# A change to a kernel

A Trainium2 kernel in Tile for eight cores. Each change is traced through the code before it is run; then its result is given, and at the end why.

## The inputs

From the reference program:

~~~python
kernel_name = 'mk_decoder_preln_d1_seqx_r2_f0b5b6'
~~~

The reference program's inputs, by name, type and shape, before any split over the cores:

~~~text
x: bfloat16 [2, 2048, 512]
ctx_1024: bfloat16 [2, 77, 512]
L0_attn_W_q: bfloat16 [512, 512]
L0_attn_W_k: bfloat16 [512, 512]
L0_attn_W_v: bfloat16 [512, 512]
L0_attn_W_o: bfloat16 [512, 512]
L0_ffn_weights: bfloat16 [512, 512]
L0_ffn_scale: bfloat16 [512]
L0_ffn_bias: bfloat16 [512]
~~~

## The kernel

This version passes the check below. Parts that the changes do not touch are left out, as marked.

~~~python
import ml_dtypes
import numpy as np
import concourse.bass as bass
from concourse import mybir
B, S, D, H, DK, FC = 2, 2048, 512, 16, 32, 77
# ... lines 6 to 14 stand in the diff
        "x": ("core_a", None, None),
        "ctx_1024": ("core_a", None, None),
        "L0_attn_W_q": heads,
        "L0_attn_W_k": heads,
        "L0_attn_W_v": heads,
    }
def _tables():
    inv = 1.0 / 10000.0 ** (np.arange(0, DK, 2, dtype=np.float32) / DK)
# ... lines 23 to 29 left out
class Clock:
    LAT = 0.2
# ... lines 32 to 34 left out
    def op(self, eng, cost, ready=0.0):
        start = max(self.t[eng], ready + self.LAT)
        self.t[eng] = start + cost
        return self.t[eng]
    def pe(self, cols, mode, ready=0.0):
        start = max(self.t["pe"] + (0.11 if mode != self.mode else 0.0), ready + self.LAT)
        self.mode = mode
        self.t["pe"] = start + cols / 1950.0
        return self.t["pe"]
def kernel(tc, ins, outs):
    nc = tc.nc
    bf, f32, f16 = mybir.dt.bfloat16, mybir.dt.float32, mybir.dt.float16
# ... lines 47 to 50 left out
    ck = Clock()
# ... lines 52 to 59 left out
    tok0 = nc.sync.snap((pid_sp % 4) * 128)
    tok0s = nc.sync.snap((pid_sp % 4) * 64)
    with (
        tc.manual_schedule(engines={ET.PE, ET.Activation, ET.DVE, ET.Pool, ET.SP}),
        tc.sbuf_pool(name="const", bufs=1) as cp,
        tc.sbuf_pool(name="xin", bufs=2) as xp,
# ... lines 66 to 76 stand in the diff
        cmat = cp.tile([128, 256], bf, name="cmat")
        ident, pswap = cmat[:, 0:128], cmat[:, 128:256]
        wraw = {nm: cp.tile([128, 512], bf, name=f"w{nm}") for nm in ("q", "k", "v")}
        A_.preload_act_table_set("natural_log_exp_and_others")
        def load_w(nm):
            nc.sync.dma_start(out=wraw[nm][:], in_=ins[f"L0_attn_W_{nm}"][:, :])
        for n in range(4):
            nc.sync.dma_start(out=xg[0][:, n, :], in_=x[0, n * 128 : (n + 1) * 128, :])
            if n == 0:
                nc.sync.dma_start(out=cmat[:], in_=cst_d[:, :])
        load_w("q")
        load_w("k")
        nc.sync.dma_start(out=rope[0][:], in_=rope_d[0])
        load_w("v")
        for grp in range(1, 4):
            nc.sync.dma_start(
                out=xg[grp][:],
                in_=x[0, grp * 512 : (grp + 1) * 512, :].rearrange("(n p) d -> p n d", p=128),
            )
            nc.sync.dma_start(out=rope[grp][:], in_=rope_d[grp])
        wo_raw = cp.tile([128, 4, 512], bf, name="wo_raw")
        nc.sync.dma_start(out=wo_raw[:], in_=ins["L0_attn_W_o"][:, :].rearrange("(n p) d -> p n d", p=128))
        wf_raw = cp.tile([128, 4, 512], bf, name="wf_raw")
        nc.sync.dma_start(out=wf_raw[:], in_=ins["L0_ffn_weights"][:, :].rearrange("(n p) d -> p n d", p=128))
        ctx_sb = cp.tile([FC, 512], bf, name="ctx_sb")
        nc.sync.dma_start(out=ctx_sb[:], in_=ctx[0, :, :])
        fscale = cp.tile([128, 4], bf, name="fscale")
        with nc.allow_non_contiguous_dma("small per-row scale"):
            nc.sync.dma_start(out=fscale[:], in_=ins["L0_ffn_scale"][:].rearrange("(n p) -> p n", p=128))
# ... lines 106 to 112 stand in the diff
            nc.sync.dma_start(out=t[:], in_=x[0, bass.ds(off + grp * 512 + qo, n), :])
            xown.append(t)
        dummy = cp.tile([128, 512], bf, name="dummy")
        V_.memset(dummy[:], 0.5)
        epsc = cp.tile([128, 1], f32, name="epsc")
        V_.memset(epsc[:], EPS)
        ones = cp.tile([128, 32], bf, name="ones")
# ... lines 120 to 140 stand in the diff
        rs = [cp.tile([128, 4], f32, name=f"rs{grp}") for grp in range(4)]
        def stats(grp, lo, hi):
            st = wp.tile([128, 2, 6], f32, name="st")
            for n in range(lo, hi):
# ... lines 145 to 171 stand in the diff
                V_.tensor_scalar(t[:], xg[grp][:, n, :], mv[grp][:, n, 0:1], rs[grp][:, n : n + 1], ALU.subtract, ALU.mult)
            else:
                G_.tensor_scalar(t[:], xg[grp][:, n, :], rs[grp][:, n : n + 1], nb[grp][:, n : n + 1], ALU.mult, ALU.add)
            xh[grp, n] = t
        def neg_mean_rstd(grp, lo, hi):
            G_.tensor_tensor(out=nb[grp][:, lo:hi], in0=mv[grp][:, lo:hi, 0], in1=rs[grp][:, lo:hi], op=ALU.mult)
            G_.tensor_scalar(nb[grp][:, lo:hi], nb[grp][:, lo:hi], -1.0, 0.0, ALU.mult, ALU.add)
        def group_rstd(grp, lo, hi):
            ve = wp.tile([128, 4], f32, name="ve")
# ... lines 181 to 283 stand in the diff
            yield e, 512
            p2 = mps.tile([128, 512], f32, name="m")
            T_.matmul(p2[:], pswap, ps[:], start=True, stop=True)
# ... lines 287 to 365 stand in the diff
                yield 0.0, 512
                ps = mps.tile([128, 4, 128], bf, name="m")
                for m in range(4):
                    T_.transpose(ps[:, m, :], wo_raw[:, m, g * 128 : (g + 1) * 128], ident)
                ck.pe(512, "f")
                evac_t(woT[:, g, :], ps[:].rearrange("p a b -> p (a b)"), 512)
            late["woT"] = woT
        def wf_task():
            sg = bp.tile([128, 4, 512], bf, name="xg")
            sm = cp.tile([128, 4], f32, name="sgm")
            fs = cp.tile([128, 4], f32, name="fs32")
            V_.tensor_copy(fs[:], fscale[:])
            for n in range(4):
                V_.tensor_scalar(sg[:, n, :], wf_raw[:, n, :], 0.0, 2.0, ALU.is_ge, ALU.mult)
                ck.op("dve", 0.33)
                if n % 2:
                    yield ck.t["dve"], 0
            for n in range(4):
                V_.tensor_reduce(out=sm[:, n : n + 1], in_=sg[:, n, :], axis=mybir.AxisListType.X, op=ALU.add)
                ck.op("dve", 0.65)
                yield ck.t["dve"], 0
            V_.tensor_scalar(sm[:], sm[:], 1.0 / 512.0, None, ALU.mult)
            for n in range(4):
                V_.tensor_scalar(sg[:, n, :], sg[:, n, :], sm[:, n : n + 1], fs[:, n : n + 1], ALU.subtract, ALU.mult)
                e = ck.op("dve", 0.33)
                if n % 2:
                    yield ck.t["dve"], 0
            wfT = bp.tile([128, 4, 512], bf, name="xg")
            for dt in range(4):
                yield e, 512
                ps = mps.tile([128, 4, 128], bf, name="m")
                for n in range(4):
                    T_.transpose(ps[:, n, :], sg[:, n, dt * 128 : (dt + 1) * 128], ident)
                ck.pe(512, "f")
                evac_t(wfT[:, dt, :], ps[:].rearrange("p a b -> p (a b)"), 512)
            late["wfT"] = wfT
        def ctx_task():
            cm = cp.tile([FC, 1], f32, name="cm")
            cc = w1.tile([FC, 512], bf, name="cc")
            V_.tensor_reduce(out=cm[:], in_=ctx_sb[:], axis=mybir.AxisListType.X, op=ALU.add)
            V_.tensor_scalar(cm[:], cm[:], 1.0 / 512.0, None, ALU.mult)
            V_.tensor_scalar(cc[:], ctx_sb[:], cm[:, 0:1], None, ALU.subtract)
            yield ck.op("dve", 1.2), 512
            cT = cp.tile([128, 4, FC], bf, name="cT")
            ps = mps.tile([128, 4, 128], bf, name="m")
            for dt in range(4):
                T_.transpose(ps[:, dt, 0:FC], cc[:, dt * 128 : (dt + 1) * 128], ident[0:FC, 0:FC])
# ... lines 413 to 418 stand in the diff
            m = wp.tile([128, 2], f32, name="lmv")
            V_.bn_aggr(m[:n], st[:n])
            e = ck.op("dve", 0.75)
            r = wp.tile([128, 1], f32, name="lrs")
            ve = wp.tile([128, 1], f32, name="lve")
            G_.tensor_scalar(ve[:n], m[:n, 1:2], 1.0, EPS, ALU.mult, ALU.add)
# ... lines 425 to 431 stand in the diff
            xt = wp.tile([128, 4, 128], bf, name="lxt")
            if final:
# ... lines 434 to 453 stand in the diff
            if final:
                A_.activation(x1[:n], wo[:n], AF.Copy)
                r, er = row_rstd(wo[:n], n)
# ... lines 457 to 483 stand in the diff
                e = ck.op("act", 0.15, e)
                V_.tensor_scalar(u[:n], u[:n], 1.0, None, ALU.add)
# ... lines 486 to 502 stand in the diff
            if final:
                A_.activation(x2[:n], op[:n], AF.Copy)
                r, er = row_rstd(op[:n], n)
# ... lines 506 to 530 stand in the diff
                cc.wait_inc(cc.sems[0], 16, acquire=[ev[:]])
# ... lines 532 to 582 stand in the diff
                if new:
                    active.append(a)
# ... lines 585 to 692 stand in the diff
~~~

## The check

Each version is built for the chip and then run in the instruction-level simulator with its race detector on. The run must end, and the outputs must be finite and agree with the reference within bounds. A version can fail by a data race, a semaphore race, a deadlock, NaN or inf, wrong values, a read of memory that it has not written, or a refusal by the build. The simulator fills memory that was never written with NaN and refuses most reads of bytes that still belong to an earlier tile. Tile gives a tile its slot at its first write; tiles of one tag take their slots in the order in which the code first writes them, while other ready work may be reordered; a deadlock over slots is found when the kernel is built.

## Change 1, to the kernel above

~~~diff
--- before.py
+++ after.py
@@ -6,9 +6,13 @@
 EPS = 1e-5
 GELU_A = 0.044715
 GELU_C = 1.5957691216057308
-NPT = 18
-CHUNKS = ((0, 0, 512), (1, 0, 512), (2, 0, 512), (3, 0, 256), (3, 256, 256))
-LAST = len(CHUNKS) - 1
+NPT = 14
+NQ = 256
+XCH = ((0, 0, 512), (1, 0, 512), (2, 0, 512), (3, 0, 256), (3, 256, 256))
+OWNER = {0: (0, 0), 1: (0, 256), 2: (1, 0), 3: (1, 256), 4: (2, 0), 5: (2, 256), 6: (3, 0), 7: (4, 0)}
+LAST = len(XCH) - 1
+BLOCKS = [(0, (0, 1)), (1, (0, 1)), (0, (2, 3)), (1, (2, 3)), (2, (0, 1, 2, 3)), (3, (0, 1, 2, 3))]
+BLOCKS += [(c, (4, 5)) for c in range(4)] + [(c, (6, 7)) for c in range(4)] + [(c, tuple(range(8))) for c in range(4, 8)]
 def input_shard_spec():
     heads = (("core_b", "hbm"), None)
     return {
@@ -66,11 +70,13 @@
         tc.sbuf_pool(name="work", bufs=2) as wp,
         tc.sbuf_pool(name="once", bufs=1) as w1,
         tc.sbuf_pool(name="big", bufs=4) as bp,
+        tc.sbuf_pool(name="od", bufs=2) as odp,
         tc.sbuf_pool(name="pt", bufs=NPT) as pp,
-        tc.psum_pool(name="sps", bufs=2) as sps,
         tc.psum_pool(name="ops", bufs=1) as ops,
-        tc.psum_pool(name="mps", bufs=2) as mps,
+        tc.psum_pool(name="mps", bufs=1) as mps,
     ):
+        sps_pool = tc.psum_pool(name="sps", bufs=2)
+        sps = sps_pool.__enter__()
         V_, A_, G_, T_ = nc.vector, nc.scalar, nc.gpsimd, nc.tensor
         xg = [bp.tile([128, 4, 512], bf, name="xg") for grp in range(4)]
         rope = [cp.tile([128, 2, 512], f16, name=f"rope{grp}") for grp in range(4)]
@@ -106,7 +112,7 @@
         biasb = cp.tile([128, 512], bf, name="biasb")
         nc.sync.dma_start(out=biasb[:], in_=ins["L0_ffn_bias"][:].unsqueeze(0).to_broadcast([128, 512]))
         xown = []
-        for j, (grp, qo, nq) in enumerate(CHUNKS):
+        for j, (grp, qo, nq) in enumerate(XCH):
             n = nq // 4
             t = cp.tile([n, 512], bf, name=f"xown{j}")
             off = tok0 if n == 128 else tok0s
@@ -120,21 +126,14 @@
         V_.memset(ones[:], 1.0)
         neghalf = cp.tile([128, 4], f32, name="neghalf")
         G_.memset(neghalf[:], -0.5)
-        masks, zero1 = [], cp.tile([128, 1], f32, name="zero1")
-        G_.memset(zero1[:], 0.0)
-        for m in range(2):
-            t = cp.tile([128, 1], f32, name=f"mask{m}")
-            for r in range(4):
-                G_.memset(t[32 * r : 32 * r + 32, :], 1.0 if r % 2 == m else 0.0)
-            masks.append(t)
-        wtile = ops.tile([128, 2, 512], f32, name="O")
+        wtile = ops.tile([128, 2, NQ], f32, name="O")
         def warm(n):
             for _ in range(n):
-                T_.matmul(wtile[:, 0, :], dummy[:, 0:128], dummy[:], start=True, stop=True)
+                T_.matmul(wtile[:].rearrange("p a b -> p (a b)"), dummy[:, 0:128], dummy[:], start=True, stop=True)
         warm(8)
         xT = [cp.tile([128, 4, 512], bf, name=f"xT{grp}") for grp in range(4)]
         KT = [cp.tile([128, 512], bf, name=f"K{g}") for g in range(4)]
-        QZ = [[cp.tile([128, 512], bf, name=f"Q{p}_{g}") for p in range(2)] for g in range(4)]
+        QT = [cp.tile([128, 512], bf, name=f"Q{g}") for g in range(4)]
         V = [cp.tile([128, 4, 128], bf, name=f"V{grp}") for grp in range(4)]
         mv = [cp.tile([128, 4, 2], f32, name=f"mv{grp}") for grp in range(4)]
         nb = [cp.tile([128, 4], f32, name=f"nb{grp}") for grp in range(4)]
@@ -145,27 +144,20 @@
                 V_.bn_stats(st[:, n - lo, :], xg[grp][:, n, :])
             for n in range(lo, hi):
                 V_.bn_aggr(mv[grp][:, n, :], st[:, n - lo, :])
-        def masked(eng, dst, src, m, sl=slice(0, 512)):
-            eng.tensor_scalar(dst[:, sl], src, masks[m][:, 0:1], zero1[:, 0:1], ALU.mult, ALU.add)
         wT = {}
         def wtrans(nm):
-            if nm == "v":
-                ps = mps.tile([128, 4, 128], bf, name="m")
-                for dt in range(4):
-                    T_.transpose(ps[:, dt, :], wraw[nm][:, dt * 128 : (dt + 1) * 128], ident)
-                t = cp.tile([128, 4, 128], bf, name="wTv")
-            else:
-                ps = sps.tile([128, 4, 256], f32, name="s")
-                for dt in range(4):
-                    T_.matmul(ps[:, dt, :], wraw[nm][:, dt * 128 : (dt + 1) * 128], cmat[:], start=True, stop=True)
-                t = cp.tile([128, 4, 256], bf, name=f"wT{nm}")
-            wT[nm] = t
-            return ps, t
+            ps = sps.tile([128, 3, 512], f32, name="s")
+            v = ps[:, 0:2, :].rearrange("p a b -> p (a b)").rearrange("p (d n) -> p d n", n=256)
+            for dt in range(4):
+                T_.matmul(v[:, dt, :], wraw[nm][:, dt * 128 : (dt + 1) * 128], cmat[:], start=True, stop=True)
+            wT[nm] = cp.tile([128, 4, 256], bf, name=f"wT{nm}")
+            return v, wT[nm]
         def ln_exp(grp, lo, hi):
             lv = wp.tile([128, 4], f32, name="lv")
             A_.activation(lv[:, lo:hi], mv[grp][:, lo:hi, 1], AF.Ln, bias=epsc[:, 0:1])
             A_.activation(rs[grp][:, lo:hi], lv[:, lo:hi], AF.Exp, scale=-0.5)
         xh = {}
+        st23 = cp.tile([128, 2, 6], f32, name="st23")
         def normalise_x(eng, grp, n):
             t = wp.tile([128, 512], bf, name=f"xh{n % 2}")
             if eng is V_:
@@ -181,103 +173,73 @@
             G_.tensor_scalar(ve[:, lo:hi], mv[grp][:, lo:hi, 1], 1.0, EPS, ALU.mult, ALU.add)
             G_.tensor_tensor(out=rs[grp][:, lo:hi], in0=ve[:, lo:hi], in1=neghalf[:, lo:hi], op=ALU.pow)
             neg_mean_rstd(grp, lo, hi)
-        def xtrans(grp, n):
-            ps = mps.tile([128, 4, 128], bf, name="m")
-            for dt in range(4):
-                T_.transpose(ps[:, dt, :], xh[grp, n][:, dt * 128 : (dt + 1) * 128], ident)
-            return ps
-        def evac_x(eng, ps, grp, n):
-            dst = xT[grp][:, :, n * 128 : (n + 1) * 128]
-            if eng is A_:
-                A_.activation(dst, ps[:], AF.Copy)
-            else:
-                V_.tensor_copy(dst, ps[:])
-        stats(0, 0, 2)
-        stats(0, 2, 4)
-        psq, tq = wtrans("q")
-        warm(2)
-        psk, tk = wtrans("k")
-        warm(3)
-        ln_exp(0, 0, 2)
-        ln_exp(0, 2, 4)
-        for n in range(3):
-            normalise_x(V_, 0, n)
-        neg_mean_rstd(0, 3, 4)
-        normalise_x(G_, 0, 3)
-        A_.activation(tq[:], psq[:], AF.Copy)
-        A_.activation(tk[:], psk[:], AF.Copy)
-        for n in range(2):
-            evac_x(V_, xtrans(0, n), 0, n)
-            warm(1)
-        for n in range(2, 4):
-            evac_x(A_, xtrans(0, n), 0, n)
-        asum = cp.tile([128, 2, 2], f32, name="asum")
-        junk = w1.tile([128, 512], f32, name="lr")
-        def act_stats(grp, n):
-            A_.activation(junk[:], xg[grp][:, n, :], AF.Copy, accum_out=asum[:, 0, n : n + 1])
-            A_.activation(junk[:], xg[grp][:, n, :], AF.Square, accum_out=asum[:, 1, n : n + 1])
-        def finish_act_stats(grp):
-            mean, var = mv[grp][:, 0:2, 0], mv[grp][:, 0:2, 1]
-            V_.tensor_scalar(mean, asum[:, 0, :], 1.0 / 512.0, None, ALU.mult)
-            msq = wp.tile([128, 2], f32, name="msq")
-            V_.tensor_tensor(out=msq[:], in0=mean, in1=mean, op=ALU.mult)
-            V_.scalar_tensor_tensor(out=var, in0=asum[:, 1, :], scalar=1.0 / 512.0, in1=msq[:], op0=ALU.mult, op1=ALU.subtract)
-        def rope_add(grp, t, dst, sl, o=0):
-            n = sl.stop - sl.start
+        def rope_add(grp, t, dst, sl):
             r = wp.tile([128, 2, 256], bf, name="tt")
-            V_.tensor_tensor(out=r[:, :, :n], in0=t[:, :, sl.start - o : sl.stop - o], in1=rope[grp][:, :, sl], op=ALU.mult)
-            V_.tensor_tensor(out=dst[:, sl], in0=r[:, 0, :n], in1=r[:, 1, :n], op=ALU.add)
-        def rot0(nm, t, sl, o=0):
+            V_.tensor_tensor(out=r[:], in0=t, in1=rope[grp][:, :, sl], op=ALU.mult)
+            V_.tensor_tensor(out=dst[:, sl], in0=r[:, 0, :], in1=r[:, 1, :], op=ALU.add)
+        def project(nm, t, grp, sl):
             for half in range(2):
                 for dt in range(4):
-                    T_.matmul(
-                        t[:, half, sl.start - o : sl.stop - o], wT[nm][:, dt, half * 128 : half * 128 + 128], xT[0][:, dt, sl],
-                        start=dt == 0, stop=dt == 3,
-                    )
-        def mask_q(sl):
-            masked(G_, QZ[0][1], qf[:, sl], 1, sl)
-            A_.activation(QZ[0][0][:, sl], qf[:, sl], AF.Copy, scale=masks[0][:, 0:1])
+                    T_.matmul(t[:, half, :], wT[nm][:, dt, half * 128 : half * 128 + 128], xT[grp][:, dt, sl], start=dt == 0, stop=dt == 3)
+        def bank(t, i):
+            return t[:, i, :].rearrange("p (a b) -> p a b", a=2)
         ha, hb = slice(0, 256), slice(256, 512)
-        k0, k1, k2 = slice(0, 128), slice(128, 384), slice(384, 512)
-        qa = sps.tile([128, 2, 512], f32, name="s")
-        qb = sps.tile([128, 2, 512], f32, name="s")
-        qf = wp.tile([128, 512], bf, name="qkf")
-        rot0("q", qa, ha)
-        stats(1, 2, 3)
-        rope_add(0, qa, qf, ha)
-        psv, tv = wtrans("v")
-        act_stats(1, 0)
-        mask_q(ha)
-        act_stats(1, 1)
-        rot0("q", qb, hb)
-        pk0 = mps.tile([128, 2, 128], f32, name="m")
-        rot0("k", pk0, k0)
-        V_.tensor_copy(tv[:], psv[:])
-        rope_add(0, qb, qf, hb)
-        mask_q(hb)
-        rope_add(0, pk0, KT[0], k0)
-        pk1 = mps.tile([128, 2, 256], f32, name="m")
-        rot0("k", pk1, k1, 128)
-        finish_act_stats(1)
-        ln_exp(1, 0, 2)
-        stats(1, 3, 4)
-        rope_add(0, pk1, KT[0], k1, 128)
-        group_rstd(1, 2, 4)
-        ck.t.update(pe=0.0, act=0.0, dve=1.8, pool=1.8)
-        k_ready = [0.0, 1.5] + [1e9] * 6
-        q_ready = [0.0, 1e9, 1e9, 1e9]
+        stats(0, 0, 2)
+        ln_exp(0, 0, 2)
+        psq, tq = wtrans("q")
+        warm(1)
+        psk, tk = wtrans("k")
+        V_.bn_stats(st23[:, 0, :], xg[0][:, 2, :])
+        normalise_x(V_, 0, 0)
+        normalise_x(V_, 0, 1)
+        A_.activation(tq[:], psq, AF.Copy)
+        A_.activation(tk[:], psk, AF.Copy)
+        x01 = mps.tile([128, 2, 4, 128], bf, name="m")
+        warm(1)
+        for n in range(2):
+            for dt in range(4):
+                T_.transpose(x01[:, n, dt, :], xh[0, n][:, dt * 128 : (dt + 1) * 128], ident)
+        warm(2)
+        V_.bn_stats(st23[:, 1, :], xg[0][:, 3, :])
+        for n in range(2):
+            V_.tensor_copy(xT[0][:, :, n * 128 : (n + 1) * 128], x01[:, n, :, :])
+        for n in range(2):
+            V_.bn_aggr(mv[0][:, 2 + n, :], st23[:, n, :])
+        group_rstd(0, 2, 4)
+        t2 = sps.tile([128, 3, 512], f32, name="s")
+        t3 = sps.tile([128, 3, 512], f32, name="s")
+        project("q", bank(t2, 0), 0, ha)
+        normalise_x(V_, 0, 2)
+        normalise_x(V_, 0, 3)
+        rope_add(0, bank(t2, 0), QT[0], ha)
+        project("k", bank(t3, 0), 0, ha)
+        for n in range(2):
+            tx = (t2, t3)[n][:, 2, :].rearrange("p (a b) -> p a b", a=4)
+            for dt in range(4):
+                T_.matmul(tx[:, dt, :], xh[0, 2 + n][:, dt * 128 : (dt + 1) * 128], ident, start=True, stop=True)
+            A_.activation(xT[0][:, :, (2 + n) * 128 : (3 + n) * 128], tx, AF.Copy)
+        rope_add(0, bank(t3, 0), KT[0], ha)
+        stats(1, 0, 2)
+        group_rstd(1, 0, 2)
+        ck.t.update(pe=0.0, act=0.0, dve=1.5, pool=1.5)
+        k_ready = [0.0] + [1e9] * 7
+        q_ready = [0.0] + [1e9] * 7
         v_ready = [1e9] * 8
-        s_ready = [0.0, 0.0, 0.0, 1.8] + [1e9] * 4
-        def rotary(nm, grp):
+        s_ready = [0.0, 0.0, 2.5] + [1e9] * 5
+        psum = {"free": 0.0}
+        def evac(cost, e):
+            psum["free"] = ck.op("dve", cost, e)
+            return psum["free"]
+        def rotary_q(grp):
             p1 = mps.tile([128, 512], f32, name="m")
             for dt in range(4):
                 if dt == 2:
-                    yield 0.0, 1024
-                T_.matmul(p1[:], wT[nm][:, dt, 0:128], xT[grp][:, dt, :], start=dt == 0, stop=dt == 3)
+                    yield 0.0, 1024, "hold"
+                T_.matmul(p1[:], wT["q"][:, dt, 0:128], xT[grp][:, dt, :], start=dt == 0, stop=dt == 3)
                 e = ck.pe(512, "f")
             ps = wp.tile([128, 512], bf, name="p1s")
             V_.tensor_copy(ps[:], p1[:])
-            e = ck.op("dve", 0.65, e)
+            e = evac(0.65, e)
             t1 = wp.tile([128, 512], bf, name="t1")
             V_.tensor_tensor(out=t1[:], in0=ps[:], in1=rope[grp][:, 0, :], op=ALU.mult)
             ck.op("dve", 0.4)
@@ -287,79 +249,98 @@
             e = ck.pe(512, "f", e)
             t2 = wp.tile([128, 512], bf, name="t2")
             V_.tensor_tensor(out=t2[:], in0=p2[:], in1=rope[grp][:, 1, :], op=ALU.mult)
-            e = ck.op("dve", 0.65, e)
-            full = wp.tile([128, 512], bf, name="qkf")
-            V_.tensor_tensor(out=full[:], in0=t1[:], in1=t2[:], op=ALU.add)
+            e = evac(0.65, e)
+            V_.tensor_tensor(out=QT[grp][:], in0=t1[:], in1=t2[:], op=ALU.add)
             e = ck.op("dve", 0.45)
-            for m in range(2):
-                masked(G_, QZ[grp][m], full[:], m)
-                e = ck.op("pool", 0.75, e)
-            q_ready[grp] = e
+            q_ready[2 * grp] = q_ready[2 * grp + 1] = e
         def v_half(hg):
             grp, o = hg // 2, 2 * (hg % 2)
             yield 0.0, 512
             ps = mps.tile([128, 2, 128], f32, name="m")
             for n in range(2):
                 if n:
-                    yield 0.0, 512
+                    yield 0.0, 512, "hold"
                 for dt in range(4):
                     T_.matmul(ps[:, n, :], xT[grp][:, dt, (o + n) * 128 : (o + n + 1) * 128], wT["v"][:, dt, :], start=dt == 0, stop=dt == 3)
                 e = ck.pe(512, "f")
             V_.tensor_copy(V[grp][:, o : o + 2, :], ps[:])
-            v_ready[hg] = ck.op("dve", 0.4, e)
-        def first_chunk_task():
-            pk2 = mps.tile([128, 2, 128], f32, name="m")
-            rot0("k", pk2, k2, 384)
-            rope_add(0, pk2, KT[0], k2, 384)
+            v_ready[hg] = evac(0.4, e)
+        def prefix_task():
+            yield 0.3, 2048
+            pk = mps.tile([128, 2, 256], f32, name="m")
+            project("k", pk, 0, hb)
+            e = ck.pe(2048, "f")
+            rope_add(0, pk[:], KT[0], hb)
+            evac(0.65, e)
+            k_ready[1] = ck.op("dve", 0.3, e)
+            yield 0.3, 2048, "hold"
+            pq = ops.tile([128, 2, NQ], f32, name="O")
+            project("q", pq, 0, hb)
+            e = ck.pe(2048, "f")
+            rope_add(0, pq[:], QT[0], hb)
+            q_ready[1] = ck.op("dve", 0.95, e)
+            yield 0.0, 512
+            ps = mps.tile([128, 4, 128], bf, name="m")
+            for dt in range(4):
+                T_.transpose(ps[:, dt, :], wraw["v"][:, dt * 128 : (dt + 1) * 128], ident)
+            wT["v"] = cp.tile([128, 4, 128], bf, name="wTv")
+            V_.tensor_copy(wT["v"][:], ps[:])
+            e = evac(0.4, ck.pe(512, "f"))
+            stats(1, 2, 4)
+            group_rstd(1, 2, 4)
+            s_ready[3] = ck.op("pool", 1.3, ck.op("dve", 1.4))
+            yield e, 0
             yield from v_half(0)
+            yield from v_half(1)
+        def group_task():
             for hg in range(2, 8):
                 grp, o = hg // 2, 2 * (hg % 2)
                 sl = slice(o * 128, o * 128 + 256)
                 while s_ready[hg] > 1e8:
                     yield ck.t["pe"] + 0.1, 0
                 for n in range(o, o + 2):
-                    if hg == 2 or hg < 5 and n == o:
+                    if hg < 4 or hg == 4 and n == o:
                         normalise_x(V_, grp, n)
                         e = ck.op("dve", 0.35, s_ready[hg])
                     else:
                         normalise_x(G_, grp, n)
                         e = ck.op("pool", 0.75, s_ready[hg])
-                if hg == 2:
-                    yield from v_half(1)
-                if hg == 4:
-                    yield 0.0, 1024
-                    yield from rotary("q", 1)
                 yield e, 512
                 ps = mps.tile([128, 4, 256], bf, name="m")
                 for n in range(2):
+                    if n:
+                        yield e, 512, "hold"
                     for dt in range(4):
                         T_.transpose(ps[:, dt, n * 128 : (n + 1) * 128], xh[grp, o + n][:, dt * 128 : (dt + 1) * 128], ident)
-                e = ck.pe(1024, "f", e)
+                    e2 = ck.pe(512, "f", e)
                 V_.tensor_copy(xT[grp][:, :, sl], ps[:])
-                e = ck.op("dve", 0.65, e)
+                e = evac(0.65, e2)
                 if hg + 2 < 8:
-                    g2 = grp + 1
-                    stats(g2, o, o + 2)
-                    group_rstd(g2, o, o + 2)
-                    s_ready[hg + 2] = ck.op("pool", 1.2, ck.op("dve", 1.4))
+                    stats(grp + 1, o, o + 2)
+                    group_rstd(grp + 1, o, o + 2)
+                    s_ready[hg + 2] = ck.op("pool", 1.3, ck.op("dve", 1.4))
                 yield e, 1024
                 pk = mps.tile([128, 2, 256], f32, name="m")
                 for half in range(2):
                     if half:
-                        yield 0.0, 1024
+                        yield 0.0, 1024, "hold"
                     for dt in range(4):
                         T_.matmul(pk[:, half, :], wT["k"][:, dt, half * 128 : half * 128 + 128], xT[grp][:, dt, sl], start=dt == 0, stop=dt == 3)
                     e = ck.pe(1024, "f", e)
-                rope_add(grp, pk, KT[grp], sl, sl.start)
-                k_ready[hg] = ck.op("dve", 0.95, e)
+                rope_add(grp, pk[:], KT[grp], sl)
+                evac(0.65, e)
+                k_ready[hg] = ck.op("dve", 0.3)
                 yield from v_half(hg)
+                if hg == 3:
+                    yield 0.0, 1024
+                    yield from rotary_q(1)
         def q_task(grp):
             yield 0.0, 1024
-            yield from rotary("q", grp)
+            yield from rotary_q(grp)
         late = {}
         def evac_t(dst, src, cols):
             V_.tensor_copy(dst, src)
-            return ck.op("dve", 0.065 + cols * 0.52 / 1000)
+            return evac(0.065 + cols * 0.52 / 1000, ck.t["pe"])
         def wo_task():
             woT = bp.tile([128, 4, 512], bf, name="xg")
             for g in range(4):
@@ -413,6 +394,9 @@
             ck.pe(512, "f")
             evac_t(cT[:], ps[:, :, 0:FC], 4 * FC)
             late["cT"] = cT
+        fin = {}
+        def tmp(shape, dt, final, name):
+            return (fin["pool"] if final else mps).tile(shape, dt, name=name if final else "m")
         def row_rstd(src, n):
             st = wp.tile([128, 6], f32, name="lst")
             V_.bn_stats(st[:n], src)
@@ -425,7 +409,7 @@
             G_.tensor_tensor(out=r[:n], in0=ve[:n], in1=neghalf[:n, 0:1], op=ALU.pow)
             return r, ck.op("pool", 0.9, e)
         def transposed(src, n, final):
-            ps = mps.tile([128, 4, 128], bf, name="m")
+            ps = tmp([128, 4, 128], bf, final, "fxt")
             for dt in range(4):
                 T_.transpose(ps[:, dt, :n], src[:n, dt * 128 : (dt + 1) * 128], ident[:n, :n])
             e = ck.pe(512, "f")
@@ -434,20 +418,20 @@
                 A_.activation(xt[:, :, :n], ps[:, :, :n], AF.Copy)
             else:
                 V_.tensor_copy(xt[:, :, :n], ps[:, :, :n])
-                e = ck.op("dve", 0.4, e)
+                e = evac(0.4, e)
             return xt, e
         def tail(j, rcv, ready, final):
-            grp, qo, nq = CHUNKS[j]
+            grp, qo, nq = XCH[j]
             n = nq // 4
             if not final:
                 yield ready, 1024
-            wo = mps.tile([128, 512], f32, name="m")
+            wo = tmp([128, 512], f32, final, "fwo")
             if final:
                 T_.matmul(wo[:n], ident[:n, :n], xown[j][:], start=True, stop=False)
                 warm_tail(10)
             for g in range(4):
                 if g == 2 and not final:
-                    yield 0.0, 1024
+                    yield 0.0, 1024, "hold"
                 T_.matmul(wo[:n], rcv[:, bass.ds(slot0 + g, 1), :], late["woT"][:, g, :], start=g == 0 and not final, stop=g == 3)
                 e = ck.pe(512, "f", ready)
             x1 = wp.tile([128, 512], bf, name="x1")
@@ -457,27 +441,30 @@
                 warm_tail(2)
             else:
                 V_.tensor_tensor(out=x1[:n], in0=wo[:n], in1=xown[j][:], op=ALU.add)
-                e = ck.op("dve", 0.65, e)
+                e = evac(0.65, e)
                 r, er = row_rstd(x1[:n], n)
             yield e, 512
             xt, e = transposed(x1, n, final)
             if final:
                 warm_tail(1)
             yield e, 400
-            hp = mps.tile([128, FC], f32, name="m")
+            hp = tmp([128, FC], f32, final, "fsm")
             for dt in range(4):
                 T_.matmul(hp[:n], xt[:, dt, :n], late["cT"][:, dt, :], start=dt == 0, stop=dt == 3)
             e = ck.pe(400, "f", e)
             g = wp.tile([128, FC], bf, name="g")
-            if final:
+            if final or fin.get("gelu"):
                 A_.activation(g[:n], hp[:n], AF.Gelu_apprx_tanh, scale=r[:n, 0:1])
+                e = max(e, er) + 0.5
+                psum["free"] = e
             else:
                 h = wp.tile([128, FC], f32, name="h")
                 V_.tensor_scalar(h[:n], hp[:n], r[:n, 0:1], None, ALU.mult)
+                evac(0.15, max(e, er))
                 u = wp.tile([128, FC], f32, name="u")
                 V_.tensor_tensor(out=u[:n], in0=h[:n], in1=h[:n], op=ALU.mult)
                 V_.scalar_tensor_tensor(out=u[:n], in0=u[:n], scalar=1.0 / GELU_A, in1=h[:n], op0=ALU.add, op1=ALU.mult)
-                e = ck.op("dve", 0.7, max(e, er))
+                e = ck.op("dve", 0.5)
                 while ck.t["act"] < e and not state.get("drain"):
                     yield e, 0
                 A_.activation(u[:n], u[:n], AF.Exp, scale=-GELU_C * GELU_A)
@@ -486,17 +473,19 @@
                 V_.reciprocal(u[:n], u[:n])
                 V_.tensor_tensor(out=g[:n], in0=u[:n], in1=h[:n], op=ALU.mult)
                 e = ck.op("dve", 1.0, e)
-            op = mps.tile([128, 512], f32, name="m")
             if final:
+                op = tmp([128, 512], f32, final, "fop")
                 T_.matmul(op[:n], ident[:n, :n], x1[:n], start=True, stop=False)
                 warm_tail(3)
             yield e, 128
-            gp = mps.tile([128, 128], bf, name="m")
+            gp = tmp([128, 128], bf, final, "fsm")
             T_.transpose(gp[:FC, :n], g[:n], ident[:n, :n])
             gT = wp.tile([128, 128], bf, name="gT")
             V_.tensor_copy(gT[:FC, :n], gp[:FC, :n])
-            e = ck.op("dve", 0.15, ck.pe(128, "f", e))
+            e = evac(0.15, ck.pe(128, "f", e))
             yield e, 512
+            if not final:
+                op = tmp([128, 512], f32, final, "fop")
             T_.matmul(op[:n], gT[:FC, :n], ctx_sb[:], start=not final, stop=True)
             e = ck.pe(512, "f", e)
             x2 = wp.tile([128, 512], bf, name="x2")
@@ -506,25 +495,26 @@
                 warm_tail(2)
             else:
                 V_.tensor_tensor(out=x2[:n], in0=op[:n], in1=x1[:n], op=ALU.add)
-                e = ck.op("dve", 0.65, e)
+                e = evac(0.65, e)
                 r, er = row_rstd(x2[:n], n)
             yield e, 512
             xt, e = transposed(x2, n, final)
             if final:
                 warm_tail(1)
             yield e, 1024
-            yp = mps.tile([128, 512], f32, name="m")
+            yp = tmp([128, 512], f32, final, "fyp")
             for dt in range(4):
                 if dt == 2:
-                    yield 0.0, 1024
+                    yield 0.0, 1024, "hold"
                 T_.matmul(yp[:n], xt[:, dt, :n], late["wfT"][:, dt, :], start=dt == 0, stop=dt == 3)
                 e = ck.pe(512, "f", e)
             y = wp.tile([128, 512], bf, name="y")
             V_.scalar_tensor_tensor(out=y[:n], in0=yp[:n], scalar=r[:n, 0:1], in1=biasb[:n], op0=ALU.mult, op1=ALU.add)
+            evac(0.65, max(e, er))
             V_.tensor_scalar(y[:n], y[:n], 100.0, -100.0, ALU.min, ALU.max)
             yo = xp.tile([n, 512], bf, name=f"yo{n}")
             V_.tensor_tensor(out=yo[:], in0=x2[:n], in1=y[:n], op=ALU.add)
-            ck.op("dve", 1.2, max(e, er))
+            ck.op("dve", 0.6)
             ev = (xp if n == 64 else w1).tile([n, 8, 512], bf, name=f"ev{n}")
             with tc.collective(replica_groups=group, shared_outs=[ev[:]], sems=1) as cc:
                 cc.remote_dma_broadcast_einops(ev[:], yo[:], remote_sem=cc.sems[0], repeat="R p f -> S p R f")
@@ -532,51 +522,46 @@
             t0 = grp * 512 + qo
             for b in range(2):
                 nc.sync.dma_start(out=out[b, t0 : t0 + nq, :].rearrange("(r p) f -> p r f", p=n), in_=ev[:, 4 * b : 4 * b + 4, :])
-        wt = {}
         def warm_tail(k):
-            if not wt:
-                wt[0] = sps.tile([128, 2, 512], f32, name="s")
+            if "warm" not in fin:
+                fin["warm"] = fin["pool"].tile([128, 512], f32, name="fwarm")
             for _ in range(k):
-                T_.matmul(wt[0][:, 0, :], dummy[:, 0:128], dummy[:], start=True, stop=True)
-        def normalise(j, o, e, final):
-            nq = CHUNKS[j][2]
+                T_.matmul(fin["warm"][:], dummy[:, 0:128], dummy[:], start=True, stop=True)
+        def normalise(X, o, e):
+            nq = XCH[X][2]
             n = nq // 4
             r = w1.tile([128, 512], f32, name="rcp")
             snd = xp.tile([128, 8, n], bf, name=f"snd{n}")
-            half = snd[:, 0:4, :].rearrange("p a b -> p (a b)")
-            if not final:
-                od = w1.tile([128, 2, 512], f32, name="od")
-                if j in saved:
-                    V_.tensor_tensor(out=od[:], in0=o[:], in1=saved[j][:], op=ALU.add)
-                else:
-                    V_.tensor_copy(od[:, :, :nq], o[:, :, :nq])
-                e = ck.op("dve", 1.13 * nq / 512, e)
-                o = od
-                V_.reciprocal(r[:, :nq], o[:, 1, :nq])
-                ck.op("dve", 3.3 * nq / 512)
+            if X < LAST:
+                for lo in range(0, nq, 256):
+                    V_.reciprocal(r[:, lo : lo + 256], o[:, 1, lo : lo + 256])
+                    e = ck.op("dve", 1.7, e)
             else:
                 lr = w1.tile([128, 512], f32, name="lr")
                 A_.activation(lr[:, :nq], o[:, 1, :nq], AF.Ln)
                 A_.activation(r[:, :nq], lr[:, :nq], AF.Exp, scale=-1.0)
-            V_.tensor_tensor(out=half, in0=o[:, 0, :nq], in1=r[:, :nq], op=ALU.mult)
+                A_.preload_act_table_set("gelu_apprx_tanh_and_others")
+                fin["gelu"] = True
+            V_.tensor_tensor(out=snd[:, 0:4, :].rearrange("p a b -> p (a b)"), in0=o[:, 0, :nq], in1=r[:, :nq], op=ALU.mult)
             V_.tensor_copy(snd[:, 4:8, :], snd[:, 0:4, :])
-            e2 = ck.op("dve", 0.95)
+            e = ck.op("dve", 0.95, e)
             rcv = xp.tile([128, 8, n], bf, name=f"rcv{n}")
             with tc.collective(replica_groups=group, shared_outs=[rcv[:]], sems=1) as cc:
                 cc.remote_dma_broadcast_einops(rcv[:], snd[:], remote_sem=cc.sems[0], rearrange="R p S f -> S p R f")
                 cc.wait_inc(cc.sems[0], 16, acquire=[rcv[:]])
-            if final:
-                A_.preload_act_table_set("gelu_apprx_tanh_and_others")
-            return rcv, e2 + 2.5, e
-        tasks = [first_chunk_task(), wo_task(), q_task(2), wf_task(), ctx_task(), q_task(3)]
+            return rcv, e + 2.5
+        tasks = [prefix_task(), group_task(), q_task(2), wo_task(), ctx_task(), wf_task(), q_task(3)]
         Ptile, exp_end = {}, {}
         avq = []
         state = {"O": None, "o_free": 0.0, "width": 1}
+        od, begun = {}, set()
+        left = {X: sum(len(k) for c, k in BLOCKS if OWNER[c][0] == X) for X in range(len(XCH))}
         active = []
         def heads():
-            while len(active) < state['width'] and tasks:
+            while len(active) < state["width"] and tasks:
                 advance([tasks.pop(0), None], new=True)
-            return active
+            held = [a for a in active if len(a[1]) > 2]
+            return held or active
         def advance(a, new=False):
             try:
                 a[1] = next(a[0])
@@ -585,108 +570,127 @@
             except StopIteration:
                 if not new:
                     active.remove(a)
-        def av_ready(j, kt):
-            e = max(exp_end[j, kt], v_ready[kt // 2])
-            return max(e, state["o_free"]) if kt in (0, 8) else e
-        saved = {}
+        def ready_at(a):
+            w = a[1]
+            return w[0] if len(w) > 2 or w[1] == 0 else max(w[0], psum["free"])
+        def av_ready(c, kp, first, last):
+            e = max(exp_end[c, kp], v_ready[kp])
+            return max(e, state["o_free"]) if first else e
         def emit_av():
-            j, kt = avq.pop(0)
-            e = av_ready(j, kt)
-            first = kt == 0 or j < 2 and kt == 8
-            last = kt == 15 or j < 2 and kt == 7
+            c, kp, first, last = avq.pop(0)
+            e = av_ready(c, kp, first, last)
+            X, off = OWNER[c]
             if first:
-                state["O"] = ops.tile([128, 2, 512], f32, name="O")
+                state["O"] = ops.tile([128, 2, NQ], f32, name="O")
             O = state["O"]
-            kg, kn = kt // 4, kt % 4
+            kg = kp // 2
             for which in range(2):
-                for h in range(4):
-                    lhsT = V[kg][:, kn, 32 * h : 32 * h + 32] if which == 0 else ones[:]
-                    nq = CHUNKS[j][2]
-                    T_.matmul(
-                        O[32 * h : 32 * h + 32, which, :nq], lhsT, Ptile[j, kt, h],
-                        start=first, stop=last, tile_position=(0, 32 * h), skip_group_check=True,
-                    )
-                e2 = ck.pe(nq, "c", e)
-            if last and kt == 7:
-                saved[j] = cp.tile([128, 2, 512], f32, name=f"half{j}")
-                V_.tensor_copy(saved[j][:], O[:])
-                state["o_free"] = ck.op("dve", 1.13, e2)
-            elif last:
-                rcv, ready, state["o_free"] = normalise(j, O, e2, j == LAST)
-                tasks.append(tail(j, rcv, ready, j == LAST))
+                for f in range(2):
+                    kn = 2 * (kp % 2) + f
+                    for h in range(4):
+                        lhsT = V[kg][:, kn, 32 * h : 32 * h + 32] if which == 0 else ones[:]
+                        T_.matmul(
+                            O[32 * h : 32 * h + 32, which, :], lhsT, Ptile[c, kp, h][:, f, :],
+                            start=first and f == 0 and which == 0, stop=last and f == 1, tile_position=(0, 32 * h), skip_group_check=True,
+                        )
+                    e2 = ck.pe(NQ, "c", e)
+            if not last:
+                left[X] -= 1
+                return
+            left[X] -= 1
+            if X == LAST:
+                rcv, ready = normalise(X, O, e2)
+                tasks.append(tail(X, rcv, ready, True))
+                return
+            if X not in od:
+                od[X] = odp.tile([128, 2, 512], f32, name="od")
+            dst = od[X][:, :, off : off + NQ]
+            if c in begun:
+                V_.tensor_tensor(out=dst, in0=O[:], in1=dst, op=ALU.add)
+            else:
+                V_.tensor_copy(dst, O[:])
+            begun.add(c)
+            state["o_free"] = ck.op("dve", 0.65, e2)
+            if left[X] == 0:
+                rcv, ready = normalise(X, od[X], state["o_free"])
+                tasks.append(tail(X, rcv, ready, False))
         def fill(limit):
             while True:
                 now = ck.t["pe"]
                 if now >= limit:
                     return
                 hs = heads()
-                fit = [a for a in hs if a[1][0] + ck.LAT <= now + 0.05 and now + a[1][1] / 1950.0 + 0.1 <= limit + 0.35]
-                if fit:
+                fit = [a for a in hs if ready_at(a) + ck.LAT <= now + 0.05 and now + a[1][1] / 1950.0 + 0.1 <= limit + SLACK]
+                av_ok = avq and av_ready(*avq[0]) + ck.LAT <= now + 0.05 and now + 0.64 <= limit + SLACK
+                if av_ok and len(avq) > AVMAX:
+                    emit_av()
+                elif fit:
                     advance(fit[0])
-                    continue
-                if avq and av_ready(*avq[0]) + ck.LAT <= now + 0.05 and now + 0.64 <= limit + 0.35:
+                elif av_ok:
                     emit_av()
-                    continue
-                nxt = [v for v in [a[1][0] for a in hs] + ([av_ready(*avq[0])] if avq else []) if now < v + ck.LAT < limit]
-                if not nxt:
-                    return
-                ck.t["pe"] = min(nxt) + ck.LAT
+                else:
+                    nxt = [ready_at(a) for a in hs] + ([av_ready(*avq[0])] if avq else [])
+                    nxt = [v for v in nxt if now < v + ck.LAT < limit]
+                    if not nxt:
+                        return
+                    ck.t["pe"] = min(nxt) + ck.LAT
+        SLACK, AVMAX = 0.6, 5
         hist = []
-        order = []
-        for j0, lo, hi in ((0, 0, 8), (1, 0, 8), (0, 8, 16), (1, 8, 16)):
-            order += [(j0, kt) for kt in range(lo, hi)]
-        for j0 in range(2, len(CHUNKS)):
-            order += [(j0, kt) for kt in range(16)]
-        for step, (j, kt) in enumerate(order):
-            state["width"] = 2 if step >= 24 else 1
-            kg, kn = kt // 4, kt % 4
-            grp, qo, nq = CHUNKS[j]
-            units = [[0], [1]] if nq == 512 else [[0, 1]]
-            for u in units:
-                while True:
-                    need = max(k_ready[kt // 2], q_ready[grp])
-                    now = ck.t["pe"]
-                    if need <= now + 0.3:
-                        break
-                    hs = heads()
-                    if hs and hs[0][1][0] <= now + 0.05:
-                        advance(hs[0])
-                    elif avq and av_ready(*avq[0]) <= now and now + 0.65 <= need:
-                        emit_av()
-                    else:
-                        ck.t["pe"] = min([need] + [max(a[1][0], now + 0.01) for a in hs[:1]])
-                s = sps.tile([128, 2, len(u), nq], f32, name="s")
-                for k, p in enumerate(u):
-                    for i in range(2):
-                        r = 64 * i
-                        T_.matmul(
-                            s[:, i, k, :], KT[kg][r : r + 64, kn * 128 : (kn + 1) * 128], QZ[grp][p][r : r + 64, qo : qo + nq],
-                            start=True, stop=True, tile_position=(r, 0),
-                        )
-                e = ck.pe(512, "r", hist[-2] if len(hist) > 1 else 0.0)
-                pt = pp.tile([128, 2, len(u), nq], bf, name="pt")
-                A_.activation(pt[:], s[:], AF.Exp, scale=DK ** -0.5)
-                e = ck.op("act", 0.904, e)
-                hist.append(e)
-                exp_end[j, kt] = e
-                for k, p in enumerate(u):
-                    for i in range(2):
-                        Ptile[j, kt, 2 * i + p] = pt[:, i, k, :]
-                if u is units[-1]:
-                    avq.append((j, kt))
-                while len(avq) > (NPT // 2 - 2 if nq == 512 else NPT - 4):
+        units = []
+        for c, kps in BLOCKS:
+            for kp in kps:
+                for h in range(4):
+                    units.append((c, kp, h, kp == kps[0], kp == kps[-1]))
+        for u0 in range(0, len(units), 3):
+            state["width"] = 2 if u0 >= 100 else 1
+            batch = units[u0 : u0 + 3]
+            while True:
+                need = max(max(k_ready[kp], q_ready[c]) for c, kp, _, _, _ in batch)
+                now = ck.t["pe"]
+                if need <= now + 0.3:
+                    break
+                hs = heads()
+                if hs and ready_at(hs[0]) <= now + 0.05:
+                    advance(hs[0])
+                elif avq and av_ready(*avq[0]) <= now and now + 0.65 <= need:
                     emit_av()
-                if step == len(order) - 1 and u is units[-1]:
-                    break
-                fill(hist[-2] + ck.LAT if len(hist) > 1 else ck.t["pe"])
+                else:
+                    ck.t["pe"] = min([need] + [max(ready_at(a), now + 0.01) for a in hs[:1]])
+            nb_ = len(batch)
+            s = sps.tile([128, 3, 512], f32, name="s")
+            sv = s[:].rearrange("p b (f n) -> p b f n", f=2)
+            for f in range(2):
+                for i, (c, kp, h, _, _) in enumerate(batch):
+                    kn, qo = 2 * (kp % 2) + f, NQ * (c % 2)
+                    T_.matmul(
+                        sv[:, i, f, :], KT[kp // 2][32 * h : 32 * h + 32, kn * 128 : (kn + 1) * 128], QT[c // 2][32 * h : 32 * h + 32, qo : qo + NQ],
+                        start=True, stop=True, tile_position=(32 * h, 0),
+                    )
+            e = ck.pe(2 * NQ, "r", hist[-2] if len(hist) > 1 else 0.0)
+            pt = pp.tile([128, 3, 2, NQ], bf, name="pt")
+            A_.activation(pt[:, :nb_], sv[:, :nb_], AF.Exp, scale=DK ** -0.5)
+            e = ck.op("act", 0.051 + 0.4267 * nb_, e)
+            hist.append(e)
+            for i, (c, kp, h, first, last) in enumerate(batch):
+                Ptile[c, kp, h] = pt[:, i]
+                if h == 3:
+                    exp_end[c, kp] = e
+                    avq.append((c, kp, first, last))
+            while len(avq) > (NPT * 3) // 4 - 3:
+                emit_av()
+            if u0 + 3 >= len(units):
+                break
+            fill(hist[-2] + ck.LAT if len(hist) > 1 else ck.t["pe"])
         state["drain"] = True
-        while len(avq) > 1:
-            fit = [a for a in heads() if a[1][0] <= ck.t["pe"]]
+        sps_pool.__exit__(None, None, None)
+        fin_pool = tc.psum_pool(name="fps", bufs=1)
+        fin["pool"] = fin_pool.__enter__()
+        while avq:
+            fit = [a for a in heads() if len(a[1]) > 2 or ready_at(a) <= ck.t["pe"]]
             if fit and av_ready(*avq[0]) > ck.t["pe"]:
                 advance(fit[0])
             else:
                 emit_av()
-        while avq:
-            emit_av()
         while heads():
-            advance(min(heads(), key=lambda a: a[1][0]))
+            advance(min(heads(), key=ready_at))
+        fin_pool.__exit__(None, None, None)
~~~

### Trace

1. Hunks in order.
 - Constants: `NPT = 14`, `NQ = 256`, `XCH`, `OWNER`, `BLOCKS`; the last one sets the attention order.
 - Pools: new `odp` (2), `mps` cut to 1 buffer, `sps` entered by hand.
 - `xown` loops over `XCH`. Masks are dropped and `QZ` becomes `QT`; `wtile` shrinks to `[128, 2, NQ]`.
 - `wtrans`, the prologue and `rope_add` are rewritten on 3-bank `sps` tiles.
 - Tasks: `rotary_q`, `prefix_task` and `group_task`, with "hold" yields.
 - Tail: temporaries go through `tmp`, to `mps` or the new `fps`.
 - `normalise`, `emit_av`, `fill` and the score loop are rewritten; the score loop works on units (c, kp, h) in batches of three.
 - Ending: `sps` closed, `fps` opened.

2. PSUM space. `sps` is `[128, 3, 512]` f32, 6 KiB or 3 banks, times 2 = 6. `O` is 2*256*4 = 2048 B, 1 bank. Tag `m`: `x01` 2*4*128*2 = 2048 B, `pk` 2048 B, `[128, 4, 256]` bf 2048 B, 1 bank. Total 8 of 8. After `sps_pool.__exit__`, the tags fxt, fwo, fsm, fop, fyp, fwarm take 6 banks, again 8. `sps` was entered last, so it closes in stack order.

3. SBUF. pt goes from 18*2048 = 36864 B to 14*3072 = 43008 B. `QT` saves 4096 B. The two `od` buffers (8192 B) replace one `od` and two `half` tiles (12288 B). The net is about 2 KiB less.

4. Does `start=first and f == 0 and which == 0` leave the denominator half on stale data? Per head h the output sits in its own quadrant 32h of one bank. The Trainium skill's PSUM page says a `first_mm` matmul clears bits over the whole bank in the quadrants it writes. So which=0, f=0 clears columns 256..511 too. The first which=1 matmul, without start, overwrites and sets; f=1 adds. For later kp of the block no start occurs, so both halves add. The four starts touch four different quadrants. The idiom is sound.

5. Score row tiles. A batch writes `sv[:, i, f, :]`, with bank i per unit. Batch 0: h 0, 1, 2 in banks 0, 1, 2. Batch 1: (0,0,3), (0,1,0), (0,1,1). Within a batch two row tiles never share a bank, and f=0 and f=1 of one bank use the same row tile. Both operands start at partition 32h, matching `tile_position=(32 * h, 0)`, and 96 is a position the TensorE page allows. The last batch, 256 = 85*3 + 1, has one unit, and `pt[:, :nb_]`, `sv[:, :nb_]` stay inside what was written.

6. Can pt run out? Forced emission keeps `avq` at (14*3)//4 - 3 = 7 or fewer, so 28 units, plus 3 of an incomplete kp: 31 consecutive units. Ending at a batch boundary they span at most 11 tiles; the new one makes 12, below 14.

7. Prologue order. PE: two `wtrans`, x01 transposes, `project("q")`, `project("k")`, then the tx matmuls. DVE: normalise 0 and 1, x01 copies, `bn_aggr` of 2 and 3, normalise 2 and 3, rope adds. `t2` takes the slot that `A_.activation(tq[:], psq, ...)` releases; `t3` follows tk. No engine waits on something behind itself. `rs[0]` columns 2:4 come from `group_rstd(0, 2, 4)` and `mv` from `st23`, before normalise 2. In `project`, half 1's start clears half 0's bits, but half 0 is already complete.

8. With one `mps` buffer, can a second task take `m` while another has a half-written tile? That would deadlock on PE. Yields with an open tile: `rotary_q` dt==2, `v_half` n==1, group transposes n==1, `pk` half 1, tail `wo` g==2, `yp` dt==2. All carry "hold", and `heads()` returns only `held` then. The other tiles are read before the next yield; non-final `op` now comes after `gp` is copied. Newly started tasks yield before their first `m` tile; the final tail uses `fin["pool"]`.

9. `pq = ops.tile(... name="O")` inside `prefix_task`: could an AV accumulation be open? `av_ready` includes `v_ready`, 1e9 until `v_half(0)`, later in the same task. Forced emission needs more than 7 entries, yet chunk 1 waits for `q_ready[1]`, set after pq, when only (0,0) and (0,1) can be queued. pq therefore precedes every AV tile.

10. Is V ever read before it is written? Entry 4, (0,2), is forced after entry 11 is pushed; chunk 2 needs `rotary_q(1)`, which follows `v_half(3)`. Entry 16, (0,4), is forced at entry 23; (0,5) needed K5, after `v_half(4)`. Entry 17 waits for entry 24, needing K6, after V5. Entry 25, (0,7), is forced at entry 32; chunk 4 needs q_task(2), which from u0 >= 100 can run beside `group_task`. Here order rests on the model clock: `v_half(7)` is 1024 columns right after K7, `group_task` stands first in `active`, and about nine batches pass in between. It completes by a wide margin.

11. `od` life. X0 opens at block (0,(0,1)), X1 at chunk 2's; both close once chunks 1 and 3 finish (6,7), when `left` is 0. X2 opens at chunk 4 and X3 at chunk 6, after those closings, so two slots suffice. Chunk 0 copies in (0,1), adds in (2,3), (4,5), (6,7): `begun` covers this, and `left[0]` starts at 16. X3 writes only columns 0..255 and reads nq = 256.

12. Can polling spin forever? The Exp wait in the tail yields `e, 0`. In `fill`, now < hist[-2] + 0.2 and a fit needs e <= now - 0.15, so e is below hist[-1], the act clock, and the wait ends. In the need loop the wanted task (`group_task`, q2, q3) precedes the tails in `active`, so `hs[0]` is it unless a tail holds, and then the tail is advanced.

13. Tails and the end. Last-chunk `normalise` runs only in the drain, as forced pops never take the newest entry; `fin["pool"]` exists before the final tail starts. hp and gp share fsm, and hp is consumed by Gelu before gp. `late["woT"]` and `late["cT"]` come from tasks ahead of the tails; wfT is read only near a tail's end. `fps` tiles reuse `sps` banks behind the last Exp, ordered by tile release.

14. Operands: GpSimd touches SBUF only. Each DVE instruction takes one PSUM input (`O` with `dst`, `bank(t2, 0)` with rope), and all start at partition 0.

15. Weighing: no certain fault appeared. The riskiest new access is the denominator half accumulated without its own start, closed by `start=first and f == 0 and which == 0` on the shared bank. Next is the single `m` buffer, closed by `return held or active`. Residual doubt lies in clock-dependent task order and the mid-kernel pool swap. The forecast is a pass.

Verdict before the run: it passes the check (chance of passing: 77 in 100).

### Result

The version passed the check.

## Why change 1 passed

A near version deadlocked:

~~~text
concourse.bass_interp.DeadlockException: Deadlock detected!
Tile s_322 (needed by I-323, InstMatmult from kernel.py::662) is waiting for a slot of tag 's' (without tag= or offset=, a tile's tag is its name) of pool 'sps' (bufs=2); all of that tag's slots are held by s_274, s_275.
If the tiles on a line above must be live at the same time, raise bufs= for their tag or give some of them another tag.
Core 0, ins I-324, InstMatmult from kernel.py::662 deadlocked waiting for instruction I-323, InstMatmult from kernel.py::662 to start in instruction I-324
[cut]
~~~

From that version to this one:

~~~diff
--- before.py
+++ after.py
@@ -267,13 +267,16 @@
             v_ready[hg] = evac(0.4, e)
         def prefix_task():
+            yield 0.3, 2048
+            pk = mps.tile([128, 2, 256], f32, name="m")
+            project("k", pk, 0, hb)
+            e = ck.pe(2048, "f")
+            rope_add(0, pk[:], KT[0], hb)
+            evac(0.65, e)
+            k_ready[1] = ck.op("dve", 0.3, e)
             yield 0.3, 2048, "hold"
-            project("k", bank(t3, 1), 0, hb)
+            pq = ops.tile([128, 2, NQ], f32, name="O")
+            project("q", pq, 0, hb)
             e = ck.pe(2048, "f")
-            rope_add(0, bank(t3, 1), KT[0], hb)
-            k_ready[1] = ck.op("dve", 0.95, e)
-            yield 0.3, 2048, "hold"
-            project("q", bank(t2, 1), 0, hb)
-            e = ck.pe(2048, "f")
-            rope_add(0, bank(t2, 1), QT[0], hb)
+            rope_add(0, pq[:], QT[0], hb)
             q_ready[1] = ck.op("dve", 0.95, e)
             yield 0.0, 512
@@ -589,5 +592,5 @@
                         T_.matmul(
                             O[32 * h : 32 * h + 32, which, :], lhsT, Ptile[c, kp, h][:, f, :],
-                            start=first and f == 0, stop=last and f == 1, tile_position=(0, 32 * h), skip_group_check=True,
+                            start=first and f == 0 and which == 0, stop=last and f == 1, tile_position=(0, 32 * h), skip_group_check=True,
                         )
                     e2 = ck.pe(NQ, "c", e)
~~~

The easiest break is the two-slot `sps` tag at the handover from prologue to score loop. `t2` and `t3` take both slots, and batch 0 is issued before any task starts: its `need` is 0, and `heads()` first runs in the need loop before batch 1 (the `fill` after batch 0 has `limit` equal to `now` and returns at once). `s = sps.tile([128, 3, 512], f32, name="s")` therefore gets a slot only if every access to `t2` or `t3` precedes it.

Here that holds: their last accesses are the prologue's `rope_add` calls and the `tx` copies. `prefix_task` instead uses `pk` from `mps` and `pq` from `ops`.

The near version still wrote `project("k", bank(t3, 1), 0, hb)` and `project("q", bank(t2, 1), 0, hb)` in that task. The message says `s_322` waits while `s_274` and `s_275` hold all slots; by the hunk headers, line 662 of that version is the score loop's `T_.matmul(`, and only `t2` and `t3` are made back to back, so these are batch 0's tile, `t2` and `t3`. The releasing matmuls stood behind the waiting one in PE order. The slot rule comes from the message, the order from the code.

The other line, `start=first and f == 0 and which == 0`, guards a second fault (not run). By the Trainium skill's PSUM page, a start at `which == 1` clears the whole bank's bits in that quadrant, so the next kp would overwrite the first numerator.

On a chip. No chip run of this version is shown, and a pass in the simulator leaves that open.

The trace in hindsight. The pass was forecast, but the riskiest place was missed. Step 15 rested the forecast on steps 4 and 8. Step 4 closes the `start` fault exactly. Step 7 says "No engine waits on something behind itself" without tracing who needs the slots of `t2` and `t3` next; it holds, but the check was not made.

Step 3, "The net is about 2 KiB less": the dropped `qkf` tag frees another 2*1024 B, so it is about 4 KiB.

Step 9, "only (0,0) and (0,1) can be queued": (0,1) enters with batch 2, which itself waits for `q_ready[1]`, so only (0,0) is queued. The conclusion stands.

Step 12, "so `hs[0]` is it unless a tail holds", does not follow: `wo_task`, `ctx_task` and `wf_task` stand ahead of `q_task(3)`, so `hs[0]` may be one of them. None of them polls and each has a fixed number of yields, so the loop still ends.

Step 10's V7 order and step 13's `late` order leaned on the model clock and task order. The result settles both, and the pool swap, for the simulator.

To carry over. When prologue tiles share a small tag with a loop's tiles, check that no task run after the loop's first tile still accesses them. When two accumulators open at the same time are packed into one PSUM bank, check that no matmul but the first per quadrant carries the start flag.
